# A change to a kernel

A Trainium2 kernel in raw Bass. Each change is traced through the code before it is run; then its result is given, and at the end why.

## The inputs

From the reference program:

~~~python
kernel_name = 'mk_flamingo_gated_d2_seqx_r2_9564f7'
~~~

The reference program's inputs, by name, type and shape:

~~~text
x: float32 [2, 1024, 512]
ctx_512: float32 [2, 2048, 256]
g_xattn: float32 [2]
g_ffn: float32 [2]
L0_xattn_Wk: float32 [512, 512]
L0_xattn_bk: float32 [512]
L0_xattn_Wq: float32 [512, 512]
L0_xattn_bq: float32 [512]
L0_xattn_Wv: float32 [512, 512]
L0_xattn_bv: float32 [512]
L0_xattn_Wck: float32 [256, 512]
L0_xattn_bck: float32 [512]
L0_xattn_Wcq: float32 [512, 512]
L0_xattn_bcq: float32 [512]
L0_xattn_Wcv: float32 [256, 512]
L0_xattn_bcv: float32 [512]
L0_xattn_Wp: float32 [512, 512]
L0_xattn_bp: float32 [512]
L0_ffn_Ws: float32 [512, 8]
L0_ffn_bs: float32 [8]
L0_ffn_W1: float32 [8, 512, 2048]
L0_ffn_b1: float32 [8, 2048]
L0_ffn_W2: float32 [8, 2048, 512]
L0_ffn_b2: float32 [8, 512]
L1_xattn_Wq: float32 [512, 512]
L1_xattn_bq: float32 [512]
L1_xattn_Wk: float32 [256, 512]
L1_xattn_bk: float32 [512]
L1_xattn_Wv: float32 [256, 512]
L1_xattn_bv: float32 [512]
L1_xattn_Wo: float32 [512, 512]
L1_xattn_bo: float32 [512]
L1_ffn_Wr: float32 [512, 8]
L1_ffn_W1: float32 [8, 512, 2048]
L1_ffn_b1: float32 [8, 2048]
L1_ffn_W2: float32 [8, 2048, 512]
L1_ffn_b2: float32 [8, 512]
~~~

## The kernel

This version passes the check below. Parts that the changes do not touch are left out, as marked.

~~~python
from contextlib import ExitStack
import concourse.bass as bass
import numpy as np
from concourse import mybir
F32 = mybir.dt.float32
F32R = mybir.dt.float32r
BF16 = mybir.dt.bfloat16
FP16 = mybir.dt.float16
I32 = mybir.dt.int32
ALU = mybir.AluOpType
ACT = mybir.ActivationFunctionType
AX = mybir.AxisListType
P = 128
B, T, D = 2, 1024, 512
TC, CC = 2048, 256
HEADS, HD = 16, 32
GH = P // HD
NG = HEADS // GH
UNITS = B * NG
BLK = 512
# ... lines 21 to 24 left out
SCALE = float(np.float32(1.0 / np.sqrt(HD)))
# ... lines 26 to 28 left out
class Phase:
# ... lines 30 to 34 left out
    def __exit__(self, *what):
        if self.sems and what[0] is None and self.name != "keep":
# ... lines 37 to 42 left out
    def sb(self, name, shape, dtype=F32):
        return self.stack.enter_context(self.nc.sbuf_tensor(f"{self.name}_{name}", shape, dtype))
    def ps(self, name, shape=(P, BLK), dtype=F32):
        return self.stack.enter_context(self.nc.psum_tensor(f"{self.name}_{name}", list(shape), dtype))
    def sem(self, name):
        self.sems.append(self.stack.enter_context(self.nc.semaphore(f"{self.name}_{name}")))
        return self.sems[-1]
def constants(nc, keep, g_xattn, g_ffn):
    c = {"keep": keep}
    for name, shape, dtype in (("ident", [P, P], F32), ("identr", [P, P], F32R), ("onesf", [P, P], F32),
                               ("onesb", [P, P], BF16), ("lowerb", [P, P], BF16), ("maskq", [P, P], F32R),
                               ("maskk", [P, P], F32R), ("gates", [P, 4], F32), ("tanhg", [P, 4], F32),
                               ("slot", [P, BLK], FP16), ("eps", [P, 1], F32)):
        c[name] = keep.sb(name, shape, dtype)
    with Phase(nc, "const") as ph:
# ... lines 58 to 60 left out
        filled, made, loaded, done, ends = (ph.sem(x) for x in ("filled", "made", "loaded", "done", "ends"))
        with nc.Block() as block:
            @block.sync
            def _(sp):
# ... lines 65 to 67 left out
            def _(pool):
# ... lines 69 to 73 left out
                pool.affine_select(out=c["ident"][:, :], in_=zero[:, :], compare_op=ALU.not_equal, fill=1.0,
# ... lines 75 to 82 left out
            def _(dve):
                dve.wait_ge(made, 1)
                dve.tensor_copy(c["identr"][:, :], c["ident"][:, :])
                dve.tensor_copy(c["maskq"][:, :], tri[:, 0, :])
                dve.tensor_copy(c["maskk"][:, :], tri[:, 1, :])
                dve.tensor_copy(c["lowerb"][:, :], tri[:, 2, :])
                dve.tensor_copy(c["onesb"][:, :], c["onesf"][:, :])
                dve.tensor_copy(c["slot"][:, :], sloti[:, :]).then_inc(done, 1)
                dve.wait_ge(done, 1)
            @block.scalar
            def _(act):
# ... lines 94 to 97 left out
def project(nc, name, c, src, tokens, width, norm, rows_out, cols_out):
    C, NT, J = width // P, BLK // P, tokens // BLK
    units = 4 * (len(rows_out) + len(cols_out))
    n_rows = 4 * len(rows_out)
    RING = 4
# ... lines 103 to 105 left out
    with Phase(nc, name) as ph:
# ... lines 107 to 110 left out
        xin = ph.sb("xin", [P, NT, width])
        xn = ph.sb("xn", [P, NT, width]) if norm else xin
# ... lines 113 to 120 left out
        bank = [ph.ps(f"bank{n}") for n in range(RING)]
        turn = [ph.ps(f"turn{n}") for n in range(2)]
# ... lines 123 to 131 left out
        before = [sum(stores[q] for q in range(k % RING, k, RING)) for k in range(units)]
# ... lines 133 to 139 left out
        with nc.Block() as block:
            @block.sync
            def _(sp):
                for s in range(RING):
                    sp.sem_inc(stored[s], 1)
                for n, (w, bias, _) in enumerate(rows_out + cols_out):
# ... lines 146 to 175 left out
            def _(pool):
                pool.dma_start(xin[:, :, :], src[0:BLK, :].rearrange("(t p) d -> p t d", p=P)).then_inc(x_in, DMA)
                with pool.Fori(1, B * J) as i:
                    pool.wait_ge(x_used, i)
                    pool.sem_inc(x_asked, 1)
# ... lines 181 to 183 left out
            def _(pe):
                def turn_tokens(i):
                    pe.wait_ge(normed, i + 1)
                    for ch in range(C):
                        pe.wait_ge(xT_ready, i * C + (ch + 1))
                        for t in range(NT):
                            mm = pe.transpose(turn[ch % 2][:, t * P:(t + 1) * P], xn[:, t, ch * P:(ch + 1) * P],
                                              c["ident"][:, :])
                        mm.then_inc(turned, 1)
                def body(i, par, last):
                    pe.wait_ge(xT_ready, i * C + (C + 2))
                    for k in range(units):
                        if k == TURN_AT and not last:
# ... lines 197 to 203 left out
                        for ch in range(C):
                            for w, x in ((wH, xH), (wH, xL), (wL, xH)):
                                w, x = w[k // 4][:, ch, :], x[par][:, ch, :]
                                if k < n_rows:
                                    w = w[:, part]
                                    mm = pe.matmul(bank[k % RING][:, :], w, x, start=n == 0, stop=n == 3 * C - 1)
                                else:
                                    x = x[:, part]
                                    mm = pe.matmul(bank[k % RING][:, :], x, w, start=n == 0, stop=n == 3 * C - 1)
                                n += 1
                        mm.then_inc(product, 1)
                pe.sem_inc(product, 1)
# ... lines 216 to 218 left out
            def _(act):
# ... lines 220 to 229 left out
                def body(i, par, last):
                    for k in range(units):
                        if k == NORM_AT and not last:
                            deviation(i + 1)
                        if k == TURN_AT and not last:
# ... lines 235 to 250 left out
            def _(dve):
                dve.sem_inc(evacuated, RING)
                dve.sem_inc(xT_ready, 2)
                links = 2 if norm else 0
                def prepare(i, first=False):
                    dve.wait_ge(x_in, i * DMA + DMA)
                    if norm:
# ... lines 258 to 261 left out
                        dve.sem_inc(stats_ready, 1)
# ... lines 263 to 270 left out
                        for t in range(NT):
                            op = dve.tensor_scalar(xn[:, t, :], xin[:, t, :], mv[:, t, 0:1], rstd[:, t:t + 1],
                                                   ALU.subtract, ALU.mult)
                        op.then_inc(normed, 1)
                        dve.wait_ge(normed, i + 1)
                        dve.sem_inc(x_used, 1)
                    else:
                        dve.sem_inc(normed, 1)
                def turned_low(i, par):
# ... lines 280 to 283 left out
                    if not norm:
                        dve.sem_inc(x_used, 1)
                def body(i, par, last):
                    rows = 0
                    for k in range(units):
                        if k == NORM_AT and not last:
                            prepare(i + 1)
                        if k == TURN_AT and not last:
# ... lines 292 to 314 left out
class Job:
    def __init__(self, kind, buf, keys, causal):
        self.kind, self.buf, self.keys, self.causal = kind, buf, keys, causal
        self.kb = keys // P
        self.steps = []
        for qb in range(T // BLK):
            n = min(self.kb, (qb + 1) * BLK // P) if causal else self.kb
            whole = qb * BLK // P + 1 if causal else n
            self.steps += [(qb, kb, max(0, kb * P - qb * BLK) if causal else 0, kb == n - 1,
                            n > 4 and (kb == 0 or kb % 2 == 1) and kb < min(n - 2, whole)) for kb in range(n)]
        self.maxima = []
        for qt in range(T // P):
            n = (qt + 1) * P if causal else keys
            self.maxima += [(qt, h, part, min(BLK, n - part * BLK)) for h in range(GH)
                            for part in range((n + BLK - 1) // BLK)]
    def groups(self):
        out = []
        for m, (qt, h, part, _) in enumerate(self.maxima):
            if part % 2:
                out[-1].append(m)
            else:
                out.append([m])
        return out
    def adds(self, n):
        return sum(x[4] and x[1] > 0 for x in self.steps[:n])
    def gathers(self, n):
        return sum(x[4] and x[1] == 0 for x in self.steps[:n])
    def pooled_block(self, s):
        return any(x[4] for x in self.steps if x[0] == self.steps[s][0])
    def first_sum(self, s):
        return all(x[4] for x in self.steps[:s] if x[0] == self.steps[s][0])
def timetable(b_job, a_job, late):
    if b_job is None:
        return [("group", n) for n in range(len(a_job.groups()))] + [("top",), ("rows",)]
    SCORE, FOUR, REDUCE, FIXED, DIVISION, SIGNAL = 0.43, 1.83, 1.04, 60, 4500, 200
    n = len(b_job.steps)
    places = []
    for s in range(n + 1):
        if s < n:
            cols = BLK - b_job.steps[s][2]
            places += [("scores", s, h, SCORE * cols) for h in range(GH)]
        if s:
            cols, last, pooled = BLK - b_job.steps[s - 1][2], b_job.steps[s - 1][3], b_job.steps[s - 1][4]
            if last and not b_job.first_sum(s - 1) and b_job.pooled_block(s - 1):
                places.append(("gathered sums", s - 1, FOUR * BLK))
            places.append(("values", s - 1, FOUR * cols))
            if not pooled:
                places.append(("sums", s - 1, FOUR * cols))
# ... lines 363 to 379 stand in the diff
                    events.append(("top",))
                    rows_at = k + 6
            if k == rows_at:
                events.append(("rows",))
        if not todo or rows_at and rows_at <= end + 6:
            return events
    raise AssertionError("the maxima find no place")
def attention(nc, name, c, jobs, body, repeats, sources, yT, ring=2):
    bufs = sorted({j.buf for j in jobs})
    size = {b: next(j for j in jobs if j.buf == b).keys for b in bufs}
    LOADS = 8
    with Phase(nc, name) as ph:
        KS = {b: ph.sb(f"keys{b}", [P, GH, size[b]], F32R) for b in bufs}
        QS = {b: ph.sb(f"queries{b}", [P, GH, T], F32R) for b in bufs}
        VS = {b: ph.sb(f"values{b}", [P, size[b] // P, P]) for b in bufs}
        RING = ring
        probs = ph.sb("probs", [P, RING, GH, BLK])
        psums = ph.sb("psums", [P, GH, BLK])
        pooled_sum, gathered = ph.sem("pooled_sum"), ph.sem("gathered")
        y = ph.sb("y", [P, T])
        numer = ph.sb("numer", [P, BLK])
        denom = ph.sb("denom", [P, BLK])
        parts = {k: ph.sb(f"parts{k}", [P, GH * T // P, size[b] // BLK])
# ... lines 403 to 410 stand in the diff
        (scored, exped, valued, max_ready, max_read, top_ready, row_ready, row_set, normed, y_stored, inverted,
         ones_set, cleared) = (
            ph.sem(x) for x in ("scored", "exped", "valued", "max_ready", "max_read", "top_ready", "row_ready",
                                "row_set", "normed", "y_stored", "inverted", "ones_set", "cleared"))
# ... lines 415 to 421 stand in the diff
            a = jobs[w + 1] if w + 1 < len(jobs) else None
            b = jobs[w] if w >= 0 else None
            late = 0
            if b is not None and a is not None:
                late = 9 if (w >= 1 and jobs[w - 1].buf == a.buf) else 1
            windows.append((w, b, a, timetable(b, a, late)))
        def counts(w_list):
# ... lines 429 to 435 stand in the diff
                n["qblocks"] += T // BLK if b else 0
                n["stores"] += 1 if b else 0
# ... lines 438 to 444 stand in the diff
        def run(eng, emit):
            emit(windows[0], 0, counts([]))
            with eng.Fori(0, repeats) as i:
                for k in range(body):
                    emit(windows[1 + k], i, counts(windows[:1 + k]))
            for k in range(1 + repeats * body, len(windows)):
                before = counts(windows[:k])
                emit(windows[k], repeats, {x: before[x] - repeats * per[x] for x in before})
        def uses(w):
            job = jobs[w]
            k = sum(1 for q in jobs[:w] if q.buf == job.buf)
            r = sum(1 for q in jobs[:body] if q.buf == job.buf)
            return (k, r) if w < repeats * body else (k - repeats * r, r)
        def unit(w):
            r = sum(1 for q in jobs[:body] if q.kind == jobs[w].kind)
            k = sum(1 for q in jobs[:w] if q.kind == jobs[w].kind)
            return (k, r) if w < repeats * body else (k - repeats * r, r)
        with nc.Block() as block:
            @block.sync
            def _(sp):
                def load(w, i, ahead, top_unit=None):
                    job = jobs[w]
                    queries, keys, values = sources[job.kind]
                    k, r = unit(w)
                    u = i * r + (k + ahead)
                    if top_unit is not None:
                        u = nc.s_assert_within(u, 0, top_unit)
                    done = loaded[job.buf]
                    for row, half in ((0, 0), (1, 1), (2, 0)):
                        sp.dma_start(KS[job.buf][row * HD:(row + 1) * HD, :, :].bitcast(F32),
                                     keys[bass.ds(u, 1), :, half, :].rearrange("u (h d) n -> (u d) h n", d=HD)
                                     ).then_inc(done, DMA)
                    for row, half in ((0, 0), (1, 0), (2, 1)):
                        sp.dma_start(QS[job.buf][row * HD:(row + 1) * HD, :, :].bitcast(F32),
                                     queries[bass.ds(u, 1), :, half, :].rearrange("u (h d) n -> (u d) h n", d=HD)
                                     ).then_inc(done, DMA)
                    for half in range(2):
                        t = job.kb // 2
                        sp.dma_start(VS[job.buf][:, half * t:(half + 1) * t, :],
                                     values[bass.ds(u, 1), half * t * P:(half + 1) * t * P, :]
                                     .rearrange("u (t p) f -> p (u t) f", p=P)).then_inc(done, DMA)
                sp.sem_inc(row_set, 1)
                sp.sem_inc(y_stored, 1)
                for b in bufs:
                    load(next(w for w, j in enumerate(jobs) if j.buf == b), 0, 0)
                def emit(window, i, n):
                    w, b, a, _ = window
                    if a is not None:
                        sp.wait_ge(row_ready, i * per["rows"] + (n["rows"] + 1))
                        for h in range(GH):
                            sp.dma_start(QS[a.buf][3 * HD:3 * HD + 1, h, :].bitcast(F32)
                                         .rearrange("o (t q) -> o t q", q=P),
                                         topT[h * (T // P):(h + 1) * (T // P), :].bitcast(F32)
                                         ).then_inc(row_set, DMA)
                    if b is not None:
                        sp.wait_ge(normed, i * per["qblocks"] + (n["qblocks"] + T // BLK + 1))
                        k, r = unit(w)
                        sp.dma_start(yT[bass.ds(i * r + k, 1), :, :].rearrange("u p n -> (u p) n"), y[:, :]
                                     ).then_inc(y_stored, DMA)
                    later = [q for q in range(w + 1, len(jobs)) if b is not None and jobs[q].buf == b.buf]
                    if later:
                        sp.wait_ge(valued, i * per["steps"] + (n["steps"] + RING + len(b.steps)))
                        ahead = sum(1 for z in jobs[w:later[0]] if z.kind == b.kind)
                        if w < body and (repeats - 1) * body + later[0] >= len(jobs):
                            sp.sem_inc(buffer_free, 1)
                            with sp.If(i < repeats - 1):
                                load(w, i, ahead, len([q for q in jobs if q.kind == b.kind]) - 1)
                        else:
                            load(w, i, ahead)
                run(sp, emit)
                sp.wait_ge(y_stored, 1 + DMA * len(jobs))
            @block.gpsimd
            def _(pool):
                for b in bufs:
                    op = pool.memset(KS[b][3 * HD:3 * HD + 1, :, :].bitcast(F32), 1.0)
                    op.then_inc(ones_set, 1)
                pool.sem_inc(pooled_sum, 1)
                def emit(window, i, n):
                    _, b, _, _ = window
                    for s, (qb, kb, n0, last, pooled) in enumerate(b.steps if b else []):
                        if not pooled or kb == 0:
                            continue
                        k = n["adds"] + b.adds(s)
                        if kb == 1:
# ... lines 529 to 535 stand in the diff
                                               probs[:, (n["steps"] + s) % RING, heads, :], ALU.add
                                               ).then_inc(pooled_sum, 1)
                run(pool, emit)
            @block.tensor
            def _(pe):
                pe.sem_inc(valued, RING)
                def emit(window, i, n):
                    w, b, a, events = window
                    if b is not None:
                        pe.wait_ge(row_set, i * (GH * DMA * per["rows"]) + (GH * DMA * n["rows"] + 1))
                    steps, maxima, qblocks = n["steps"], n["maxima"], n["qblocks"]
                    a_waited = False
                    def row_scores(out, m):
                        qt, h, part, cols = a.maxima[m]
                        mm = pe.matmul(out[:, 0:cols], QS[a.buf][0:3 * HD, h, qt * P:(qt + 1) * P],
                                       KS[a.buf][0:3 * HD, h, part * BLK:part * BLK + cols],
                                       start=True, stop=True)
                        if a.causal and part * BLK + cols == (qt + 1) * P:
                            mm = pe.matmul(out[:, cols - P:cols], c["identr"][:, :], c["maskq"][:, :],
                                           start=False, stop=True, skip_group_check=True)
                        return mm
                    for event in events:
# ... lines 558 to 575 stand in the diff
                                pe.wait_ge(loaded[a.buf], i * (LOADS * DMA * r) + LOADS * DMA * (k + 1))
                                a_waited = True
# ... lines 578 to 584 stand in the diff
                                pe.wait_ge(loaded[a.buf], LOADS * DMA)
# ... lines 586 to 605 stand in the diff
                                right = psums if pooled and kb == 0 else probs[:, (steps + s) % RING]
                            elif event[0] == "sums":
                                acc, first, right = den, b.first_sum(s), probs[:, (steps + s) % RING]
                            else:
                                k = n["adds"] + b.adds(s)
                                pe.wait_ge(pooled_sum, i * (2 * per["adds"]) + (2 * k + 1))
                                acc, first, right = den, False, psums
                            for h in range(GH):
                                left = VS[b.buf][:, kb, h * HD:(h + 1) * HD] if event[0] == "values" else ones
                                start = 0 if event[0] == "gathered sums" else n0
                                mm = pe.matmul(acc[h * HD:(h + 1) * HD, start:], left, right[:, h, start:],
                                               start=first, stop=last and event[0] != "gathered sums",
                                               skip_group_check=True)
                            if event[0] == "gathered sums":
                                mm.then_inc(gathered, 1)
                            elif event[0] == "sums" or pooled:
                                mm.then_inc(valued, 1)
                    if b is None:
                        pe.wait_ge(ones_set, len(bufs))
# ... lines 625 to 631 stand in the diff
                    steps = n["steps"]
                    for event in events:
                        if event[0] == "sums" and b.steps[event[1]][3]:
                            s = event[1]
                            q = n["qblocks"] + b.steps[s][0]
# ... lines 637 to 645 stand in the diff
                            out = psums
                        else:
# ... lines 648 to 662 stand in the diff
                    if any(j.causal for j in jobs if j.kind == kind):
                        dve.memset(tile[:, :, :], -3e38).then_inc(cleared, 1)
                        dve.wait_ge(cleared, 1)
                def emit(window, i, n):
                    w, b, a, events = window
                    maxima = n["maxima"]
                    for event in events:
                        if event[0] == "max":
                            qt, h, part, cols = a.maxima[event[1]]
# ... lines 672 to 678 stand in the diff
                            ms = a.groups()[g]
                            if all(a.maxima[m][3] == BLK for m in ms):
                                ms = [ms]
                            for k, m in enumerate(ms):
# ... lines 683 to 706 stand in the diff
                            out = y[:, qb * BLK:(qb + 1) * BLK]
                            q = n["qblocks"] + qb
                            dve.wait_ge(valued, i * per["steps"] + (n["steps"] + s + 1 + RING))
                            dve.tensor_copy(numer[:, :], pv[:, :]).then_inc(drained, 1)
                            dve.wait_ge(drained, i * (2 * per["qblocks"]) + (2 * q + 3))
                            dve.reciprocal(denom[:, :], denom[:, :]).then_inc(inverted, 1)
                            dve.wait_ge(inverted, i * per["qblocks"] + (q + 1))
                            dve.wait_ge(y_stored, i * (DMA * per["stores"]) + (DMA * n["stores"] + 1))
                            dve.tensor_tensor(out, numer[:, :], denom[:, :], ALU.mult).then_inc(normed, 1)
                            dve.wait_ge(normed, i * per["qblocks"] + (q + 2))
                run(dve, emit)
def out_stage(nc, name, c, yT, w_out, b_out, gate, res, dst, xn_dst, w_router, b_router, logits):
    C, NT, J = D // P, BLK // P, T // BLK
    with Phase(nc, name) as ph:
        wo = ph.sb("wo", [P, C, D])
        bo = ph.sb("bo", [P, D])
        wr = ph.sb("wr", [P, C, E])
        br = ph.sb("br", [P, E])
        yin = [ph.sb(f"yin{n}", [P, C, BLK]) for n in range(len(yT))]
        yt = ph.sb("yt", [P, C, BLK]) if len(yT) > 1 else yin[0]
        y_ready = ph.sem("y_ready")
        xres = ph.sb("xres", [P, NT, D])
        xnew = ph.sb("xnew", [P, NT, D])
        tmp = ph.sb("tmp", [P, NT, D])
        xn = ph.sb("xn", [P, NT, D])
        xT = ph.sb("xT", [P, C, BLK])
# ... lines 733 to 736 left out
        bank = [ph.ps(f"bank{n}") for n in range(4)]
        turn = [ph.ps(f"turn{n}") for n in range(2)]
        lg = ph.ps("lg", (P, NT, E))
# ... lines 740 to 745 left out
        n_weights = 4 if b_router is not None else 3
        BLOCKS = B * J
        with nc.Block() as block:
            @block.sync
            def _(sp):
# ... lines 751 to 753 left out
                if b_router is not None:
# ... lines 755 to 779 left out
            def _(pe):
                pe.wait_ge(weights, DMA * n_weights)
                def products(i, first=False):
# ... lines 783 to 788 left out
                    for t in range(NT):
                        for ch in range(C):
                            mm = pe.matmul(bank[t][:, :], yt[:, ch, t * P:(t + 1) * P], wo[:, ch, :],
                                           start=ch == 0, stop=ch == C - 1)
                        mm.then_inc(product, 1)
                def scores(i):
                    pe.wait_ge(xn_ready, i)
                    for ch in range(C):
                        pe.wait_ge(xT_ready, i * C - C + ch + 1)
                        for t in range(NT):
                            mm = pe.transpose(turn[ch % 2][:, t * P:(t + 1) * P], xn[:, t, ch * P:(ch + 1) * P],
                                              c["ident"][:, :])
                        mm.then_inc(turned, 1)
                    pe.wait_ge(xT_ready, i * C + 2)
                    pe.wait_ge(copied, i)
                    for t in range(NT):
                        for ch in range(C):
                            mm = pe.matmul(lg[:, t, :], xT[:, ch, t * P:(t + 1) * P], wr[:, ch, :],
                                           start=ch == 0, stop=ch == C - 1)
                    mm.then_inc(routed, 1)
                products(0, True)
                with pe.Fori(1, BLOCKS) as i:
                    products(i)
                    scores(i)
                scores(BLOCKS)
            @block.scalar
            def _(act):
# ... lines 816 to 819 left out
            def _(dve):
                dve.sem_inc(xT_ready, 2)
                dve.sem_inc(copied, 1)
                if b_router is None:
# ... lines 824 to 838 left out
                def residual_and_norm(i, first=False):
# ... lines 840 to 843 left out
                    dve.scalar_tensor_tensor(out=xnew[:, :, :], in0=tmp[:, :, :], scalar=gate, in1=xres[:, :, :],
                                             op0=ALU.mult, op1=ALU.add).then_inc(sum_ready, 1)
# ... lines 846 to 850 left out
                    dve.sem_inc(cleared, 1)
# ... lines 852 to 859 left out
                    for t in range(NT):
                        op = dve.tensor_scalar(xn[:, t, :], xnew[:, t, :], mv[:, t, 0:1], rstd[:, t:t + 1],
                                               ALU.subtract, ALU.mult)
# ... lines 863 to 884 left out
def route(nc, name, c, logits, k, gate, index, weight):
# ... lines 886 to 888 left out
    with Phase(nc, name) as ph:
# ... lines 890 to 909 left out
        tot = ph.ps("tot", (P, 4, E))
        pre = ph.ps("pre", (P, NTILE, E))
        col = ph.ps("col", (P, NTILE, E))
        lists = ph.ps("lists", (P, E, ST, NV))
# ... lines 914 to 919 left out
        with nc.Block() as block:
            @block.gpsimd
            def _(pool):
# ... lines 923 to 926 left out
            def _(act):
# ... lines 928 to 930 left out
            def _(pe):
# ... lines 932 to 941 left out
                for e in range(E):
                    pe.wait_ge(hot_ready, e + 1)
                    for st in range(ST):
                        for t in range(NTILE):
                            mm = pe.matmul(lists[:, e, st, :], hot[:, e % 2, t, st * P:(st + 1) * P],
                                           rec[:, t, e, :], start=t == 0, stop=t == NTILE - 1)
                    mm.then_inc(hot_used, 1)
            @block.vector
            def _(dve):
# ... lines 951 to 955 left out
                link(dve.tensor_reduce(red[:, :], logits[:, :, :], AX.X, ALU.max))
# ... lines 957 to 959 left out
                link(dve.tensor_reduce(red[:, :], prob[:, :, :], AX.X, ALU.add))
                link(dve.reciprocal(inv[:, :], red[:, :]))
                link(dve.tensor_tensor(prob[:, :, :], prob[:, :, :], over_experts(inv[:, :]), ALU.mult))
                dve.wait_ge(numbered, 1)
                for n in range(ROUNDS):
                    dve.tensor_scalar(digits[:, n, :, :], digit[:, :, :], float(4 ** (ROUNDS - 1 - n)), None,
                                      ALU.mult)
                link(dve.memset(kth[:, :], 0))
                for n in range(ROUNDS):
# ... lines 969 to 974 left out
                    with nc.allow_low_precision("small whole numbers"):
                        dve.tensor_reduce(count[:, :, :], above[:, :, :, :].rearrange("p j t e -> p j e t"),
                                          AX.X, ALU.add).then_inc(counted, 1)
                    dve.wait_ge(summed, n + 1)
                    link(dve.scalar_tensor_tensor(out=passed[:, :, :], in0=tot[:, :, :], scalar=float(k),
                                                  in1=cand[:, :, :].bitcast(F32), op0=ALU.is_ge, op1=ALU.mult))
                    link(dve.tensor_reduce(kth[:, :].bitcast(F32), passed[:, :, :].rearrange("p j e -> p e j"),
                                           AX.X, ALU.max))
# ... lines 983 to 985 left out
                with nc.allow_low_precision("small whole numbers"):
                    dve.tensor_reduce(count[:, 0, :], ge[:, :, :].rearrange("p t e -> p e t"),
                                      AX.X, ALU.add).then_inc(counted, 1)
                dve.wait_ge(summed, ROUNDS + 1)
                link(dve.tensor_scalar(need[:, :], tot[:, 0, :], -1.0, float(k), ALU.mult, ALU.add))
                def ranks(mask, n):
# ... lines 992 to 995 left out
                    while by < NTILE:
# ... lines 997 to 1004 left out
                link(dve.tensor_tensor(sel[:, :, :], sel[:, :, :], eq[:, :, :], ALU.mult))
# ... lines 1006 to 1008 left out
                link(dve.tensor_tensor(pos[:, :, :], pos[:, :, :], sel[:, :, :], ALU.mult))
# ... lines 1010 to 1026 left out
                link(dve.tensor_scalar(tokf[:, :, :], got[:, :, :, 1], float(P), None, ALU.mult))
# ... lines 1028 to 1030 left out
                link(dve.tensor_scalar(weight[:, :, :], wf[:, :, :], gate, None, ALU.mult))
def experts(nc, name, c, xn, acc, index, weight, k, w1, b1, w2, b2, gelu):
    ST, C = k // P, D // P
    UP = 2 if ST > 2 else 4
# ... lines 1035 to 1037 left out
    RING, GF = 4, 2 * BLK // k
    AHEAD = RING - 1
    TURNS = {HALF + 1: range(0, C // 2), HALF + 2: range(C // 2, C)}
    with Phase(nc, name) as ph:
# ... lines 1042 to 1058 left out
        up = [ph.ps(f"up{n}") for n in range(UP)]
        down = [ph.ps(f"down{n}") for n in range(ST)]
        turn = [ph.ps(f"turn{n}") for n in range(2)]
# ... lines 1062 to 1067 left out
        gathered, scattered = (c["keep"].sem(f"{name}_{x}") for x in ("gathered", "scattered"))
# ... lines 1069 to 1072 left out
        def ahead(e, m, last):
            if m + AHEAD < CHUNKS:
                return e, m + AHEAD
            return (None, None) if last else (e + 1, m + AHEAD - CHUNKS)
        with nc.Block() as block:
            @block.sync
            def _(sp):
# ... lines 1080 to 1096 left out
            def _(pool):
                pool.sem_inc(added, 1)
                def gather(e, first=False):
# ... lines 1100 to 1102 left out
                    pool.sem_inc(asked, 1)
                    for st in range(ST):
                        pool.indirect_dma_start(xg[:, st, :], None, xn,
                                                bass.IndirectOffsetOnAxis(ap=idx[:, st:st + 1], axis=0),
                                                compute_op=ALU.bypass).then_inc(gathered, DMA)
                def body(e, last):
                    if not last:
                        gather(e + 1)
                    for st in range(ST):
                        pool.wait_ge(y_ready, e * ST + (st + 1))
                        pool.sem_inc(asked, 1)
# ... lines 1114 to 1116 left out
                        pool.sem_inc(added, 1)
# ... lines 1118 to 1120 left out
            def _(pe):
                def turn_tokens(e, chs=range(C)):
                    pe.wait_ge(gathered, e * (ST * DMA) + ST * DMA)
                    for ch in chs:
                        pe.wait_ge(xT_ready, e * C + (ch + 1))
                        for st in range(ST):
                            mm = pe.transpose(turn[ch % 2][:, st * P:(st + 1) * P], xg[:, st, ch * P:(ch + 1) * P],
                                              c["ident"][:, :])
                        mm.then_inc(turned, 1)
                def body(e, last):
                    pe.wait_ge(xT_ready, e * C + (C + 2))
                    for m in range(CHUNKS):
                        pe.wait_ge(low_made, e * CHUNKS + (m + 1 + RING))
                        high, low = wH[:, m % RING, :], wL[:, m % RING, :]
                        if m < HALF:
                            for f in range(PART):
# ... lines 1137 to 1139 left out
                                for ch in range(C):
                                    cols = slice(ch * BLK + f * P, ch * BLK + (f + 1) * P)
                                    for w, x in ((high, xH), (high, xL), (low, xH)):
                                        mm = pe.matmul(up[ft % UP][:, 0:k], w[:, cols], x[:, ch, :],
                                                       start=n == 0, stop=n == 3 * C - 1)
                                        n += 1
                                mm.then_inc(raised, 1)
                            continue
                        if m in TURNS and not last:
                            turn_tokens(e + 1, TURNS[m])
                        pe.wait_ge(h_ready, e * FT + ((m - HALF + 1) * PART + GF))
                        for st in range(ST):
                            if m == HALF:
                                pe.wait_ge(down_read, e * ST + (st + 1))
                            for f in range(PART):
                                ft = (m - HALF) * PART + f
                                cols = slice(f * BLK, (f + 1) * BLK)
                                for n, (h, w) in enumerate(((hH, high), (hH, low), (hL, high))):
                                    mm = pe.matmul(down[st][:, :], h[:, ft, st * P:(st + 1) * P], w[:, cols],
                                                   start=ft == 0 and n == 0, stop=ft == FT - 1 and n == 2)
                            if m == CHUNKS - 1:
                                mm.then_inc(summed, 1)
                        if m < CHUNKS - 1:
                            mm.then_inc(lowered, 1)
                pe.wait_ge(b1_in, DMA)
                pe.transpose(up[0][:, 0:P], b1n, c["ident"][:, :]).then_inc(b1_turned, 1)
# ... lines 1166 to 1169 left out
            def _(act):
                act.sem_inc(gelued, UP)
                act.sem_inc(lowered, HALF - 1)
                act.sem_inc(summed, 1)
# ... lines 1174 to 1188 left out
                def body(e, last):
                    for m in range(CHUNKS):
                        if m in TURNS and not last:
                            turned_high(e + 1, TURNS[m])
                        split = ahead(e, m, last)
                        if split[0] is not None:
# ... lines 1195 to 1208 left out
            def _(dve):
                dve.sem_inc(xT_ready, 2)
                dve.sem_inc(down_read, ST)
                dve.sem_inc(low_made, RING)
                dve.sem_inc(h_ready, GF)
                def take_index(e, first=False):
                    if not first:
                        dve.wait_ge(gathered, e * (ST * DMA))
# ... lines 1217 to 1227 left out
                def body(e, last):
                    for m in range(CHUNKS):
                        if m in TURNS and not last:
                            turned_low(e + 1, TURNS[m])
                        split = ahead(e, m, last)
                        if split[0] is not None:
# ... lines 1234 to 1244 left out
                        if m == 0 and not last:
# ... lines 1246 to 1248 left out
                    for st in range(ST):
# ... lines 1250 to 1253 left out
                        dve.tensor_scalar(yo[:, st, :], tmp[:, st % 2, :], wgt[:, st:st + 1], None, ALU.mult
# ... lines 1255 to 1262 left out
def program(nc, x, ctx_512, g_xattn, g_ffn, L0_xattn_Wk, L0_xattn_bk, L0_xattn_Wq, L0_xattn_bq, L0_xattn_Wv,
# ... lines 1264 to 1270 left out
    def scratch(name, *shape):
        return nc.dram_tensor(name, shape, F32).ap()
# ... lines 1273 to 1314 left out
def kernel(**inputs):
# ... lines 1316 to 1321 left out
    for name in INPUTS:
        a = _np.ascontiguousarray(inputs[name])
        arrays[f"in_{name}_dram"] = a
        args.append(nc.dram_tensor(f"in_{name}_dram", a.shape, _mybir.dt.from_np(a.dtype),
                                   kind="ExternalInput").ap())
    args.append(nc.dram_tensor("out_0_dram", (B, T, D), _mybir.dt.float32, kind="ExternalOutput").ap())
# ... lines 1328 to 1330 left out
~~~

## The check

Each version is built for the chip and then run in the instruction-level simulator with its race detector on. The run must end, and the outputs must be finite and agree with the reference within bounds. A version can fail by a data race, a semaphore race, a deadlock, NaN or inf, wrong values, a read of memory that it has not written, or a refusal by the build. The simulator fills memory that was never written with NaN and refuses most reads of bytes that still belong to an earlier tile.

## Change 1, to the kernel above

~~~diff
--- before.py
+++ after.py
@@ -363,17 +363,17 @@
     todo = a_job.maxima if a_job else []
     end = len(places) - 22
     for ahead in range(0, 2000, 50):
-        events, done, now, reduced, rows_at = [], 0, 0.0, [0.0, float(DIVISION)], None
+        events, done, now, reduced, rows_at = [], 0, 0.0, [0.0, 0.0, float(DIVISION)], None
         for k, place in enumerate(places):
             events.append(place[:-1])
             now += place[-1]
             if place[0] == "sums" and b_job.steps[place[1]][3]:
                 reduced.append(max(now, reduced[-1]) + DIVISION)
             if done < len(todo) and place[1] >= late:
-                while done < len(todo) and reduced[-2] + SIGNAL <= now + ahead:
+                while done < len(todo) and reduced[-3] + SIGNAL <= now + ahead:
                     cols = todo[done][3]
-                    now = max(now, reduced[-2] + SIGNAL) + SCORE * cols
-                    reduced.append(max(now + SIGNAL, reduced[-1]) + REDUCE * cols + FIXED)
+                    now = max(now, reduced[-3] + SIGNAL) + SCORE * cols
+                    reduced.append(max(now + 2 * SIGNAL, reduced[-1]) + REDUCE * cols + FIXED)
                     events.append(("max", done))
                     done += 1
                 if done == len(todo):
@@ -403,8 +403,9 @@
                  for k, b in {j.kind: j.buf for j in jobs}.items()}
         top = ph.sb("top", [P, GH * T // P])
         topT = ph.sb("topT", [GH * T // P, P], F32R)
-        sc = [ph.ps(f"scores{n}", (P, 2, BLK)) for n in range(2)]
-        mx = [ph.ps(f"max{n}") for n in range(2)]
+        BANKS = 3
+        sc = ph.ps("scores", (P, BANKS, BLK))
+        mx = ph.ps("max", (P, BANKS, BLK))
         pv = ph.ps("pv")
         den = ph.ps("den")
         loaded = {b: ph.sem(f"loaded{b}") for b in bufs}
@@ -415,7 +416,6 @@
         group_ready, group_read = ph.sem("group_ready"), ph.sem("group_read")
         drained = ph.sem("drained")
         buffer_free = ph.sem("buffer_free")
-        ROWS = 2
         RB = GH * T // P
         windows = []
         for w in range(-1, len(jobs)):
@@ -429,7 +429,7 @@
             n = dict(steps=0, maxima=0, rows=0, qblocks=0, stores=0, adds=0, gathers=0)
             for _, b, a, _ in w_list:
                 n["steps"] += len(b.steps) if b else 0
-                n["maxima"] += len(a.maxima) * (b is not None) + ROWS if a else 0
+                n["maxima"] += len(a.maxima) * (b is not None) + 1 if a else 0
                 n["rows"] += 1 if a else 0
                 n["adds"] += b.adds(len(b.steps)) if b else 0
                 n["gathers"] += b.gathers(len(b.steps)) if b else 0
@@ -438,7 +438,7 @@
             return n
         in_body = windows[1:1 + body]
         per = counts(in_body)
-        assert per["maxima"] % 2 == 0 and per["steps"] % RING == 0
+        assert per["maxima"] % BANKS == 0 and per["steps"] % RING == 0 and GH * per["steps"] % BANKS == 0
         for k in range(1, repeats):
             later = windows[1 + k * body:1 + (k + 1) * body]
             assert [x[3] for x in later] == [x[3] for x in in_body]
@@ -529,7 +529,8 @@
                             pool.wait_ge(valued, i * per["steps"] + (n["steps"] + s + RING))
                         for pr in range(2):
                             heads = slice(2 * pr, 2 * pr + 2)
-                            pool.wait_ge(exped, i * (2 * per["steps"]) + (2 * (n["steps"] + s) + pr + 3))
+                            pool.wait_ge(exped, i * (GH * per["steps"]) +
+                                         (GH * (n["steps"] + s) + 2 * pr + 2 + BANKS))
                             if kb > 1:
                                 pool.wait_ge(pooled_sum, i * (2 * per["adds"]) + (2 * k + pr))
                             pool.tensor_tensor(psums[:, heads, :], psums[:, heads, :],
@@ -558,18 +559,17 @@
                         if event[0] == "scores":
                             _, s, h = event
                             qb, kb, n0, _, _ = b.steps[s]
-                            pr, hh = h // 2, h % 2
-                            if hh == 0:
-                                pe.wait_ge(exped, i * (2 * per["steps"]) + (2 * (steps + s) + pr + 1))
+                            item = GH * (steps + s) + h
+                            out = sc[:, item % BANKS, :]
+                            pe.wait_ge(exped, i * (GH * per["steps"]) + (item + 1))
                             diag = b.causal and kb * P >= qb * BLK
-                            mm = pe.matmul(sc[pr][:, hh, n0:], KS[b.buf][0:3 * HD + 1, h, kb * P:(kb + 1) * P],
+                            mm = pe.matmul(out[:, n0:], KS[b.buf][0:3 * HD + 1, h, kb * P:(kb + 1) * P],
                                            QS[b.buf][0:3 * HD + 1, h, qb * BLK + n0:(qb + 1) * BLK],
                                            start=True, stop=True)
                             if diag:
-                                mm = pe.matmul(sc[pr][:, hh, n0:n0 + P], c["identr"][:, :], c["maskk"][:, :],
+                                mm = pe.matmul(out[:, n0:n0 + P], c["identr"][:, :], c["maskk"][:, :],
                                                start=False, stop=True, skip_group_check=True)
-                            if hh == 1:
-                                mm.then_inc(scored, 1)
+                            mm.then_inc(scored, 1)
                         elif event[0] == "max":
                             if not a_waited:
                                 k, r = uses(w + 1)
@@ -578,7 +578,7 @@
                             m = event[1]
                             item = maxima + m
                             pe.wait_ge(max_read, i * per["maxima"] + (item + 1))
-                            row_scores(mx[item % 2], m).then_inc(max_ready, 1)
+                            row_scores(mx[:, item % BANKS, :], m).then_inc(max_ready, 1)
                         elif event[0] == "group":
                             g = event[1]
                             if g == 0:
@@ -586,20 +586,20 @@
                             if g >= 2:
                                 pe.wait_ge(group_read, g - 1)
                             for n_bank, m in enumerate(a.groups()[g]):
-                                mm = row_scores(sc[g % 2][:, n_bank, :], m)
+                                mm = row_scores((sc, mx)[g % 2][:, n_bank, :], m)
                             mm.then_inc(group_ready, 1)
                         elif event[0] == "rows":
                             item = maxima + len(a.maxima) * (b is not None)
                             pe.wait_ge(max_read, i * per["maxima"] + (item + 1))
                             pe.wait_ge(top_ready, i * per["rows"] + (n["rows"] + 1))
-                            pe.transpose(mx[item % 2][0:RB, 0:P], top[:, :], c["ident"][:, :]
-                                         ).then_inc(max_ready, ROWS)
+                            pe.transpose(mx[0:RB, item % BANKS, 0:P], top[:, :], c["ident"][:, :]
+                                         ).then_inc(max_ready, 1)
                         elif event[0] in ("values", "sums", "gathered sums"):
                             s = event[1]
                             qb, kb, n0, last, pooled = b.steps[s]
                             ones = c["onesf"][:, 0:HD]
                             if event[0] == "values":
-                                pe.wait_ge(exped, i * (2 * per["steps"]) + (2 * (steps + s) + 4))
+                                pe.wait_ge(exped, i * (GH * per["steps"]) + (GH * (steps + s + 1) + BANKS))
                                 if kb == 0:
                                     pe.wait_ge(drained, i * (2 * per["qblocks"]) + (2 * (qblocks + qb) + 1))
                                 acc, first = pv, kb == 0
@@ -625,7 +625,7 @@
                 run(pe, emit)
             @block.scalar
             def _(act):
-                act.sem_inc(exped, 2)
+                act.sem_inc(exped, BANKS)
                 act.sem_inc(gathered, 1)
                 def emit(window, i, n):
                     w, b, _, events = window
@@ -637,9 +637,9 @@
                             act.wait_ge(normed, i * per["qblocks"] + (q + 1))
                             act.wait_ge(valued, i * per["steps"] + (steps + s + 1 + RING))
                             act.activation(denom[:, :], den[:, :], ACT.Copy).then_inc(drained, 1)
-                        if event[0] != "scores" or event[2] % 2 == 0:
+                        if event[0] != "scores":
                             continue
-                        s, pr = event[1], event[2] // 2
+                        _, s, h = event
                         _, kb, n0, _, pooled = b.steps[s]
                         if pooled and kb == 0:
                             act.wait_ge(gathered, i * per["gathers"] + (n["gathers"] + b.gathers(s) + 1))
@@ -648,15 +648,16 @@
                             act.wait_ge(valued, i * per["steps"] + (steps + s + 1))
                             if s >= RING and b.steps[s - RING][4] and b.steps[s - RING][1] > 0:
                                 k = n["adds"] + b.adds(s - RING)
-                                act.wait_ge(pooled_sum, i * (2 * per["adds"]) + (2 * k + pr + 2))
+                                act.wait_ge(pooled_sum, i * (2 * per["adds"]) + (2 * k + h // 2 + 2))
                             out = probs[:, (steps + s) % RING]
-                        act.wait_ge(scored, i * (2 * per["steps"]) + (2 * (steps + s) + pr + 1))
-                        act.activation(out[:, 2 * pr:2 * pr + 2, n0:], sc[pr][:, :, n0:],
+                        item = GH * (steps + s) + h
+                        act.wait_ge(scored, i * (GH * per["steps"]) + (item + 1))
+                        act.activation(out[:, h, n0:], sc[:, item % BANKS, n0:],
                                        ACT.Exp, scale=SCALE).then_inc(exped, 1)
                 run(act, emit)
             @block.vector
             def _(dve):
-                dve.sem_inc(max_read, 2)
+                dve.sem_inc(max_read, BANKS)
                 dve.sem_inc(drained, 1)
                 dve.sem_inc(normed, 1)
                 for kind, tile in parts.items():
@@ -672,7 +673,7 @@
                             item = maxima + event[1]
                             dve.wait_ge(max_ready, i * per["maxima"] + (item + 1))
                             dve.tensor_reduce(parts[a.kind][:, h * (T // P) + qt, part:part + 1],
-                                              mx[item % 2][:, 0:cols], AX.X, ALU.max).then_inc(max_read, 1)
+                                              mx[:, item % BANKS, 0:cols], AX.X, ALU.max).then_inc(max_read, 1)
                         elif event[0] == "group":
                             g = event[1]
                             dve.wait_ge(group_ready, g + 1)
@@ -683,24 +684,24 @@
                                 first, width = (m[0], len(m)) if isinstance(m, list) else (m, 1)
                                 qt, h, part, cols = a.maxima[first]
                                 op = dve.tensor_reduce(parts[a.kind][:, h * (T // P) + qt, part:part + width],
-                                                       sc[g % 2][:, k:k + width, 0:cols], AX.X, ALU.max)
+                                                       (sc, mx)[g % 2][:, k:k + width, 0:cols], AX.X, ALU.max)
                             op.then_inc(group_read, 1)
                         elif event[0] == "top" and b is None:
                             dve.wait_ge(group_read, len(a.groups()))
                             dve.tensor_reduce(top[:, :], parts[a.kind][:, :, :], AX.X, ALU.max
                                               ).then_inc(top_ready, 1)
                         elif event[0] == "top":
-                            dve.wait_ge(max_read, i * per["maxima"] + (maxima + len(a.maxima) + 2))
+                            dve.wait_ge(max_read, i * per["maxima"] + (maxima + len(a.maxima) + BANKS))
                             dve.tensor_reduce(top[:, :], parts[a.kind][:, :, :], AX.X, ALU.max
                                               ).then_inc(top_ready, 1)
                         elif event[0] == "rows":
                             item = maxima + len(a.maxima) * (b is not None)
                             dve.wait_ge(max_ready, i * per["maxima"] + (item + 1))
                             dve.wait_ge(row_set, i * (GH * DMA * per["rows"]) + (GH * DMA * n["rows"] + 1))
-                            dve.tensor_scalar(topT[:, :], mx[item % 2][0:RB, 0:P], -1.0, None, ALU.mult
+                            dve.tensor_scalar(topT[:, :], mx[0:RB, item % BANKS, 0:P], -1.0, None, ALU.mult
                                               ).then_inc(row_ready, 1)
                             dve.wait_ge(row_ready, i * per["rows"] + (n["rows"] + 1))
-                            dve.sem_inc(max_read, ROWS)
+                            dve.sem_inc(max_read, 1)
                         elif event[0] == "sums" and b.steps[event[1]][3]:
                             s = event[1]
                             qb = b.steps[s][0]
~~~

### Trace

1. The hunks, in order.
- `timetable`: `reduced` starts with three entries, looks back three, and adds `2 * SIGNAL`. This only moves "max", "top" and "rows" events.
- PSUM: `sc` and `mx` become single tensors of shape (P, 3, 512). `ROWS` is removed.
- `counts`: the rows item counts 1 instead of 2. The assert now tests divisibility by `BANKS`.
- Pool: the `exped` wait is rescaled.
- PE: scores are per head, in bank `item % 3`, and `scored` is incremented per head. Maxima and the transpose go to `mx[:, item % 3]`. Groups alternate `(sc, mx)`. The "values" wait is rescaled.
- ACT: `exped` starts at 3, with one Exp per head.
- DVE: `max_read` starts at 3, the reads follow the new banks, the "top" wait uses `BANKS`, and rows increments by 1.

2. PSUM space. Each 512-column fp32 slice is 2 KiB, one bank. Before: 2×2 + 2 + 1 + 1 = 8 banks. After: 3 + 3 + `pv` + `den` = 8 banks, 16384 bytes of 16384. It fits, and every matmul output stays inside one bank.

3. The asserts. A causal job has 4 + 8 = 12 steps and 4 × (4×1 + 4×2) = 48 maxima, plus 1 = 49 items. A cross job with 2048 keys has 32 steps and 4×8×4 = 128 maxima, plus 1 = 129. The calls to `attention` are left out, so `body` is not printed.
- 129 = 3 × 43, so a cross-only body meets the maxima condition. Its steps give 4 × 32 × body, which 3 divides only if 3 divides `body`.
- A causal-only body gives steps 48 × body, which is fine, and maxima 49 × body, which needs 3 to divide `body`.
- A mixed body of c causal and x cross jobs needs 49c + 129x ≡ c ≡ 0 and 48c + 128x ≡ 2x ≡ 0 (mod 3). Both c and x must be multiples of 3.
- Other key lengths: 1024 keys without causality give 16 steps (64 items) and 64 + 1 = 65 maxima, again needing a multiple of 3. 512 keys give 8 steps (32 items) and 33 maxima, where the steps need a multiple of 3.

So the assert holds only for a body whose job counts suit 3, and the diff does not touch the callers. What the printed lines suggest about `body` is taken up in step 4.

4. What constrains `body`? The code handles a trailing part, `range(1 + repeats * body, len(windows))`, and `if w < body and (repeats - 1) * body + later[0] >= len(jobs)`. With `UNITS = 8` jobs per kind, a body of 3 repeated twice plus a tail of 2 is possible, and so are bodies of 2 or 4. `late = 9 if jobs[w - 1].buf == a.buf else 1` shows patterns where buffers alternate with period 2 and also patterns where they do not. `ahead = sum(... z.kind == b.kind)` and `parts` per kind allow for mixed kinds, for example two causal buffers and one cross buffer, or one of each. In `load(w, i, ahead)` the later job of one buffer is loaded with `jobs[w]`'s kind, so a buffer belongs to one kind. `counts(in_body)` sums `a = jobs[w+1]`, the same multiset cyclically. The old assert needed even maxima: 48 + 2 and 128 + 2 are always even, so it constrained nothing. A one-kind body alternating two buffers has even length, so 3 must come from a length of 6. With 8 jobs that leaves one repeat. A mixed body of one causal and one cross job gives 49 + 129 = 178 and 48 + 128 = 176, neither divisible by 3. Two causal and one cross gives 227 and 224, also not divisible. The deciding lines are left out, but the small periodic bodies all miss.

5. Correction to the range of step 4. A body of one cross job with one buffer gives maxima 129, which passes, and steps 128, which fails. One causal job gives 49, which fails. Only bodies of three jobs per kind survive. The question stays open on an unseen line, so the rest is traced on its own.

6. Score banks. For item j, PE waits `exped >= j + 1`. `exped` is 3 plus the number of finished Exps, so Exps 0..j−3 are done, and j−3 was the last reader of bank j % 3. For j = 0, 1, 2 the wait passes at once. For j = 3, bank 0, it needs 4, meaning Exp 0 is done. ACT waits `scored >= j + 1`, and that increment sits on the last matmul of item j. Closed by these two waits.

7. Consumers of `exped`. "values" for step s waits 4(s+1) + 3, so all four heads of step s are done. Pool waits 4s + 2pr + 2 + 3, so heads up to 2pr + 1 of step s are done. With `kb == 1` the `psums` of step s−1 are covered as well. ACT's `pooled_sum` wait, `2k + h // 2 + 2`, is the old count for the pair holding h. A cycle would need PE to wait on an Exp that waits on later PE work. Scores of step s+1, h = 3, need Exp (s+1, 0). That Exp waits `valued >= s + 2`, which with start value `RING` = 2 means step s−1 is valued, and step s−1 is issued before scores s+1. On the `kb == 0` pooled path it waits on `gathered` from the previous block, whose "gathered sums" for last step s is placed after the scores of s+1.

8. That placement needs following. In `places`, iteration s+1 appends all four ("scores", s+1, h), then ("gathered sums", s), ("values", s), ("sums", s). Take s as the last step of qb 0 in the cross job, s = 15. There n = 16 > 4, so step 0 is pooled with `kb == 0`, and so is step 16. Step 15 is last, not `first_sum`, and in a pooled block, so ("gathered sums", 15) exists.
- ACT for step 16, h = 0: `act.wait_ge(gathered, ... n["gathers"] + b.gathers(16) + 1)` = 2. `gathered` starts at 1, so it needs the increment from "gathered sums" 15.
- PE, scores (16, 3): item 67 waits `exped >= 68`, so 65 Exps, items 0..64. Item 64 is Exp (16, 0).
- "gathered sums" 15 stands after scores (16, 3) in PE's stream.

PE waits at item 67 for Exp 64, ACT waits before Exp 64 for `gathered`, and only PE increments it, later. In the old code four banks held all heads, and the waits 2s + pr + 1 with start value 2 needed only step s−1's Exps. The cycle is new and holds on every schedule. A causal job alone has qb 0 with n = 4, not pooled, and qb 1 pooled, so a following causal job's step 0 is not pooled and it escapes. Any non-causal job with more than 4 key blocks hits it.

9. Maxima, briefly. Item m waits `max_read >= m + 1` with start value 3, so item m−3 is read. "top" waits for all reduces. In window −1 the transpose writes `mx` bank 0 after `top_ready`, which follows `group_read` for all groups. The first scores follow `row_set`. These close.

10. Weighing. No race was found in steps 6, 7 and 9. The assert of steps 3 to 5 would stop the build first if it failed, but it depends on a `body` that is not printed. The printed lines show a certain cycle among `exped`, `gathered` and PE order at step 16 of the 2048-key job. The forecast is a deadlock, with a build refusal as the alternative.

Verdict before the run: it deadlocks (chance of passing: 4 in 100).

### Result

The version deadlocked.

~~~text
DeadlockException: Deadlock detected!
simulate(): machine quiescent with 8 timeline(s) still parked — deadlock:
  Core 0: PE waits for ACT, ACT waits for PE.
  The program has branches, so an instruction said to be still to come may never run.
  Core 0: PE is stuck at I-9956 (Matmult, kernel.py:566): cross0_exped (Sem179) is 67 and must be >= 68. ACT I-14379 (Activation, kernel.py:655) adds 1 on each pass of its loop, and ACT is stuck in that loop at I-14789; 639 more instructions would add to it.
  Core 0: ACT is stuck at I-14789 (RegisterAlu, just before kernel.py:655): cross0_gathered (Sem174) is 1 and must be >= 2. PE I-9969 (Matmult, kernel.py:616) would add 1, but comes 7 instructions after I-9956, where PE is stuck; 9 more instructions would add to it.
  Core 0: DVE is stuck at I-18197 (TensorReduce, kernel.py:675): cross0_max_ready (Sem181) is 78 and must be >= 79. PE I-9292 (Matmult, kernel.py:551) adds 1 on each pass of its loop, and PE is stuck in that loop at I-9956; 515 more instructions would add to it.
  Core 0: SP is stuck at I-8156 (DMACopy, kernel.py:495): cross0_row_ready (Sem184) is 1 and must be >= 2. DVE I-18436 (TensorScalarPtr, kernel.py:701) would add 1, but comes 113 instructions after I-18197, where DVE is stuck; 3 more instructions would add to it.
  Core 0: PL is stuck at I-8415 (RegisterAlu, just before kernel.py:536): cross0_valued (Sem180) is 17 and must be >= 19. PE 
~~~

## Trying a fix

Step 8 names this cycle: PE at line 566 holds `exped` 67 against 68, ACT holds `gathered` 1 against 2; DVE, SP and PL follow, and the message is cut in PE's second entry. The repair places "gathered sums" before scores (16, 3); ahead of the four scores is simplest.

~~~diff
--- before.py
+++ after.py
@@ -351,11 +351,11 @@
     places = []
     for s in range(n + 1):
+        if s and b_job.steps[s - 1][3] and not b_job.first_sum(s - 1) and b_job.pooled_block(s - 1):
+            places.append(("gathered sums", s - 1, FOUR * BLK))
         if s < n:
             cols = BLK - b_job.steps[s][2]
             places += [("scores", s, h, SCORE * cols) for h in range(GH)]
         if s:
-            cols, last, pooled = BLK - b_job.steps[s - 1][2], b_job.steps[s - 1][3], b_job.steps[s - 1][4]
-            if last and not b_job.first_sum(s - 1) and b_job.pooled_block(s - 1):
-                places.append(("gathered sums", s - 1, FOUR * BLK))
+            cols, pooled = BLK - b_job.steps[s - 1][2], b_job.steps[s - 1][4]
             places.append(("values", s - 1, FOUR * cols))
             if not pooled:
~~~

"gathered sums" 15 now needs only the additions through step 13, whose scores are already issued, and `den` was started by the sums of step 2. It therefore increments `gathered` before PE can wait on Exp (16, 0). Semaphore totals and PSUM use stay the same. The places of the maxima move slightly, so `timetable` could fail to fit them, and the run has not yet exercised later windows; both risks look small. Chance of passing: 88 in 100.

The patched version passed the check.

The pass confirms the cycle and the cure; the patched version was not run on a chip. One reading is false: "PE's second entry" is the line of PL, stuck on `cross0_valued`. Placing the event before all four scores is a little more order than needed, since `item` 64 to 66 can be issued without it. PE gives up issuing those three scores ahead of the `pooled_sum` wait.

## Why change 1 failed

The rule comes from the code, and the message confirms it: a wait cannot be met by an increment that stands later in a stream that stays blocked until that wait passes. The late placement of "gathered sums" is older than the change. It was harmless then, because four score banks held a whole step, so no score of a step waited for an Exp of that step.

A chip would hang too (not run): the Trainium skill's "Debugging Trainium Hangs" names unsatisfiable semaphore waits as a cause of hangs.

The trace in hindsight. Step 8 decided it. Its "Any non-causal job with more than 4 key blocks hits it" holds: with `n > 4` both query blocks pool `kb == 0`, so the first step of the second block follows a pooled block inside the same window. Steps 3 to 5 left the assert open on the unprinted `body`, and step 4 guessed its patterns. The simulator ran as far as `cross0`, so the assert did not refuse the kernel, and the patched version keeps the same assert. Step 4's "the small periodic bodies all miss" was too wide: a body of three jobs of one kind meets the assert, as step 5 allowed. Step 5's "Only bodies of three jobs per kind survive" is too narrow: by the counts of step 3 a body of six jobs of one kind meets it too.

To carry over. When a producer gets a new or earlier wait on its consumer, as when a ring of buffers shrinks below the number of items issued in a row, list every other wait that the consumer must pass before it frees the slot. Check that each increment those waits need from the producer, directly or through another engine, stands before the producer's blocking wait in program order.
